# A change to a kernel

A Trainium2 kernel in raw Bass. Each change is traced through the code before it is run; then its result is given, and at the end why.

## The inputs

From the reference program:

~~~python
kernel_name = 'mk_conv_seq_d1_conv_nhwc96_fe286c'
_drawn_inputs = setup_inputs
def setup_inputs(seed: int = 0):
    np.random.seed(seed)
    _w = jnp.asarray
    def _rec_inputs():
        import jax
        import jax.numpy as jnp
        _gk = jax.random.key(seed)
        x = -9.26e-05 + 0.9999 * jax.random.normal(jax.random.fold_in(_gk, 1), (8, 512, 96, 96), jnp.float32)
        return x
    x = _rec_inputs()
    def _L0_conv_setup():
        import jax, jax.numpy as jnp
        import numpy as np
        B, C, H, W = (8, 512, 96, 96)
        CQ = C // 8
        NEG = jnp.float32(1e+30)
        ks = jax.random.split(jax.random.key(seed), 8)
        s = 0.05
        return {'x': jax.random.normal(ks[0], (B, C, H, W), jnp.float32), 'Wq': jax.random.normal(ks[1], (CQ, C), jnp.float32) * s, 'bq': jnp.zeros((CQ,), jnp.float32), 'Wk': jax.random.normal(ks[2], (CQ, C), jnp.float32) * s, 'bk': jnp.zeros((CQ,), jnp.float32), 'Wv': jax.random.normal(ks[3], (C, C), jnp.float32) * s, 'bv': jnp.zeros((C,), jnp.float32), 'gamma': jnp.full((1,), 0.1, jnp.float32)}
    _L0_conv_all = _L0_conv_setup()
    _L0_conv_in = {k: v for k, v in _L0_conv_all.items() if k in ('Wq', 'bq', 'Wk', 'bk', 'Wv', 'bv', 'gamma', )}
    del _L0_conv_all
    return {
        "x": x,
        "L0_conv_Wq": _L0_conv_in["Wq"],
        "L0_conv_bq": _L0_conv_in["bq"],
        "L0_conv_Wk": _L0_conv_in["Wk"],
        "L0_conv_bk": _L0_conv_in["bk"],
        "L0_conv_Wv": _L0_conv_in["Wv"],
        "L0_conv_bv": _L0_conv_in["bv"],
        "L0_conv_gamma": _L0_conv_in["gamma"],
    }
def setup_inputs(seed=0):
    import zlib
    import numpy as np
    out = dict(_drawn_inputs(seed))
    spreads = {'L0_conv_bq': (0.0, 0.321), 'L0_conv_bk': (0.0, 0.8), 'L0_conv_bv': (0.0, 0.8)}
    factors = {}
    for name, (base, spread) in spreads.items():
        noise = np.random.default_rng([zlib.crc32(name.encode()), seed]).standard_normal(out[name].shape)
        drawn = base * np.exp(spread * noise) if base else spread * noise
        out[name] = jnp.asarray(drawn.astype(out[name].dtype))
    for name, factor in factors.items():
        out[name] = (out[name] * factor).astype(out[name].dtype)
    return out
~~~

## The kernel

This version passes the check below. Parts that the changes do not touch are left out, as marked.

~~~python
from contextlib import ExitStack
import concourse.bass as bass
from concourse import mybir
ALU = mybir.AluOpType
ACT = mybir.ActivationFunctionType
AX_X = mybir.AxisListType.X
AX_XY = mybir.AxisListType.XY
F32 = mybir.dt.float32
F32R = mybir.dt.float32r
P = 128
N = 96
POS = N * N
ROWS = 4
CP = ROWS * N
CHUNKS = N // ROWS
ERING = 4
PRING = 3
PRING_C = 4
PIECE = 2
PIECES = N // PIECE
CRING = 6
RRING = 3
CBANKS = 4
RBANKS = 4
BLOCK = 32
BLOCKS = N // BLOCK
A_FIRST, A_LAST = 6, 17
B_FIRST, B_LAST = 18, 22
B_EACH = 5
def a_chunks(n):
    return [2 * (n - A_FIRST), 2 * (n - A_FIRST) + 1] if A_FIRST <= n <= A_LAST else []
def b_groups(n):
    first = (n - B_FIRST) * B_EACH
    return list(range(first, min(first + B_EACH, CHUNKS))) if B_FIRST <= n <= B_LAST else []
def out_slot(n):
    return n % (CHUNKS - 1)
def criss_cross_attention(nc, x, x_col, x_row, wqk_t, wv_t, bqk, bv, gamma, out):
    B = x.shape[0]
    C = wv_t.shape[0]
    CT = C // P
    CQ = wqk_t.shape[1] // 2
    assert x.shape[1] == CHUNKS and x.shape[2] == P and x.shape[3] == CT * CP and 2 * CQ == P
    HALVES = 2
    halves = [slice(h * CT // HALVES, (h + 1) * CT // HALVES) for h in range(HALVES)]
    SLOT = CT * CP
    e_dram = nc.dram_tensor("e_scratch", (2, B, CHUNKS, BLOCKS, N, ROWS * BLOCK), F32, kind="Internal").ap()
    ctx = ExitStack()
    with ctx:
        def sb(name, shape, dt=F32, at=None):
            return (at or ctx).enter_context(nc.sbuf_tensor(name, shape, dt))
        def sem(name):
            return ctx.enter_context(nc.semaphore(name))
        with ExitStack() as s1:
            XA = sb("XA", [P, 2, CT, CP], F32, s1)
            Sx = sb("Sx", [P, 2, CT, CP], F32R, s1)
            E = sb("E", [P, ERING, CP], F32, s1)
            KQ = sb("KQ", [P, POS], F32, s1)
            Kg = sb("Kg", [P, 2, CP], F32, s1)
            st = sb("st", [P, 4, N], F32, s1)
            mx_c = sb("mx_c", [P, N], F32, s1)
            zs_c = sb("zs_c", [P, N], F32, s1)
        with ExitStack() as s2:
            sb("below_first", [P, 12, CT, CP], F32, s2)
            XA_first = sb("XA_first", [P, 2, CT, CP], F32, s2)
            Sx_first = sb("Sx_first", [P, 2, CT, CP], F32R, s2)
            raw_v = sb("raw_v", [P, CT, C], F32, s2)
            raw_qk = sb("raw_qk", [P, CT, P], F32, s2)
        Y = sb("Y", [P, CHUNKS + 1, CT, CP])
        SX_SLOTS, E_SLOT, KQ_SLOT, KG_SLOT = (2, 3), 4, 5, 11
        Wv_hi = sb("Wv_hi", [P, CT, C], F32R)
        Wv_lo = sb("Wv_lo", [P, CT, C], F32R)
        Wqk_hi = sb("Wqk_hi", [P, CT, P], F32R)
        Wqk_lo = sb("Wqk_lo", [P, CT, P], F32R)
        XT_r = sb("XT_r", [P, RRING, PIECE, C])
        with ExitStack() as s3:
            XT_c = sb("XT_c", [P, CRING - RRING, PIECE, C], F32, s3)
        Sy = sb("Sy", [P, 2, CT, CP], F32R)
        Pe = sb("Pe", [N, PRING, CP])
        Pt = sb("Pt", [P, 2, CP])
        Q = sb("Q", [P, 2, CP])
        with ExitStack() as s4:
            mx_r = sb("mx_r", [N, N], F32, s4)
            zs_r = sb("zs_r", [N, N], F32, s4)
        F = sb("F", [N, 2, BLOCKS, N])
        ident = sb("ident", [N, N])
        bqk_sb = sb("bqk_sb", [P, 1])
        gamma_sb = sb("gamma_sb", [P, 1])
        bv_sb = sb("bv_sb", [P, CT])
        bank = [ctx.enter_context(nc.psum_tensor(f"bank{i}", [P, 512], F32)) for i in range(8)]
        oc_ps, or_ps, proj_ps = (*bank[0:3], bank[5]), (bank[7], *bank[0:3]), bank[3:5]
        ec_ps, st_ps = bank[5:7], bank[7][0:N, 0:2 * N].rearrange("p (k n) -> p k n", k=2)
        f_ps = (bank[6][0:N, 0:BLOCKS * N], bank[7][0:N, 2 * N:(2 + BLOCKS) * N])
        def xa(a, m):
            return XA_first[:, m % 4 - 2, :, :] if a == 0 and m % 4 >= 2 else XA[:, m % 2, :, :]
        def sx(a, m):
            return Sx_first if a == 0 and m % 2 else Sx
        def split_halves(a):
            return halves if a else [halves[0], slice(CT // HALVES, CT - 1)]
        def qk_ps(a, m):
            return bank[3] if a == 0 and m % 2 else bank[5]
        def er_ps(a, m):
            return bank[4] if a == 0 and m % 2 else bank[6]
        def turns(a):
            return 2 if a == 0 else 1
        def mx(along):
            return mx_r[:, :] if along else mx_c[0:N, :]
        def zs(along):
            return zs_r[:, :] if along else zs_c[0:N, :]
        def weights(i):
            if i >= CHUNKS:
                return Pe[:, i % PRING, :]
            j = i % PRING_C
            return Pe[:, j, :] if j < PRING else Q[0:N, 0, :]
        def by_row(at):
            return at.rearrange("p (b r f) -> p r b f", b=BLOCKS, r=ROWS)
        def by_block(at):
            return at.rearrange("p (b r f) -> p b r f", b=BLOCKS, r=ROWS)
        def per_block(at):
            return at.rearrange("k (p q) -> k q p", q=BLOCKS).unsqueeze(2).to_broadcast((N, BLOCKS, BLOCKS, BLOCK))
        def column_piece(i):
            j = i % CRING
            return XT_r[:, j, :, :] if j < RRING else XT_c[:, j - RRING, :, :]
        wqk_in, wv_in, small_in = sem("wqk_in"), sem("wv_in"), sem("small_in")
        w_hi_made, w_lo_made, gbv_made = sem("w_hi_made"), sem("w_lo_made"), sem("gbv_made")
        ident_made, zeros_made = sem("ident_made"), sem("zeros_made")
        xt_zeroed, kg_zeroed = sem("xt_zeroed"), sem("kg_zeroed")
        xa_in = [sem(f"xa_in{j}") for j in range(2)]
        xa_first_in = [sem(f"xa_first_in{j}") for j in range(4)]
        x_hi_made, x_lo_made, x_half_used = sem("x_hi_made"), sem("x_lo_made"), sem("x_half_used")
        qk_summed, kq_evicted = sem("qk_summed"), sem("kq_evicted")
        q_gathered, k_gathered = sem("q_gathered"), sem("k_gathered")
        e_summed, e_maxed, e_shifted = sem("e_summed"), sem("e_maxed"), sem("e_shifted")
        e_exped, c_masked, z_summed = sem("e_exped"), sem("c_masked"), sem("z_summed")
        e_stored = [sem(f"e_stored{j}") for j in range(ERING)]
        st_turned, st_step, st_exped = sem("st_turned"), sem("st_step"), sem("st_exped")
        f_chooser, f_ready, f_turned, f_made = sem("f_chooser"), sem("f_ready"), sem("f_turned"), sem("f_made")
        p_in = [sem(f"p_in{j}") for j in range(PRING_C)]
        q_zeroed = sem("q_zeroed")
        p_scaled, p_turned = sem("p_scaled"), sem("p_turned")
        xtc_in = [sem(f"xtc_in{j}") for j in range(CRING)]
        xtr_in = [sem(f"xtr_in{j}") for j in range(RRING)]
        o_summed = sem("o_summed")
        c_moved_dve, c_moved_act, r_added = sem("c_moved_dve"), sem("c_moved_act"), sem("r_added")
        y_hi_made, y_lo_made, y_half_used = sem("y_hi_made"), sem("y_lo_made"), sem("y_half_used")
        proj_summed, out_made = sem("proj_summed"), sem("out_made")
        xres_in = [sem(f"xres_in{j}") for j in range(2)]
        out_stored, last_stored = [sem(f"out_stored{j}") for j in range(2)], sem("last_stored")
        by_dma = (*xa_in, *xa_first_in, *e_stored, *p_in, *xtc_in, *xtr_in, *xres_in, *out_stored, last_stored)
# ... lines 149 to 152 left out
        START = {**{s: 16 for s in by_dma}, **{s: 8 for s in (*by_pe, *by_act, *by_dve, *by_pool)}}
        def past(s, n):
            return n + START[s]
        def e_no(a, i):
            return a * (2 * CHUNKS) + i + 1
        def p_no(b, i):
            return b * (2 * CHUNKS) + i + 1
        def p_buffer(i):
            return i % PRING if i >= CHUNKS else i % PRING_C
        def p_loads(b, i):
            if p_buffer(i) == PRING:
                return b * (CHUNKS // PRING_C) + i // PRING_C + 1
            each = CHUNKS // PRING_C + CHUNKS // PRING
            return b * each + (CHUNKS // PRING_C + (i - CHUNKS) // PRING if i >= CHUNKS else i // PRING_C) + 1
        def o_no(b, i):
            return b * (2 * N) + i + 1
# ... lines 169 to 174 left out
        def e_landed(eng, a, i):
            eng.wait_ge(e_stored[i % ERING], past(e_stored[i % ERING], 16 * (a * (2 * CHUNKS // ERING) + i // ERING + 1)))
        def batches(eng, prologue, whole, last):
            prologue()
            for b in range(B - 1):
# ... lines 180 to 183 left out
        def _(sp):
# ... lines 185 to 192 left out
            def load_xa_first(m):
                if m >= 4:
                    sp.wait_ge(x_lo_made, past(x_lo_made, (m - 3) * HALVES))
                    sp.wait_ge(qk_summed, past(qk_summed, m - 3))
                sp.dma_start(xa(0, m).rearrange("p t n -> p (t n)"), x[0, m, :, :]).then_inc(xa_first_in[m % 4], 16)
            def store_row_energies(a, m):
                sp.wait_ge(e_exped, past(e_exped, e_no(a, m)))
                sp.dma_start(e_dram[1, a, m, :, :, :].rearrange("b i x -> i b x"),
                             E[0:N, m % ERING, :].rearrange("p (b x) -> p b x", b=BLOCKS))\
                    .then_inc(e_stored[m % ERING], 16)
            def store_column_energies(a, g):
                sp.wait_ge(c_masked, past(c_masked, a * CHUNKS + g + 1))
                sp.dma_start(e_dram[0, a, g, :, :, :].rearrange("b i x -> i b x"),
                             E[0:N, g % ERING, :].rearrange("p (b x) -> p b x", b=BLOCKS))\
                    .then_inc(e_stored[g % ERING], 16)
            def load_p(b, i):
                along, n = i // CHUNKS, i % CHUNKS
                if i == PRING:
                    sp.wait_ge(e_summed, past(e_summed, e_no(b, 2 * CHUNKS - 1)))
                else:
                    back = PRING_C if PRING < i < CHUNKS + PRING else PRING
                    sp.wait_ge(p_turned, past(p_turned, p_no(b, i - back)))
                e_landed(sp, b, n if along else CHUNKS + n)
                sp.dma_start(weights(i), e_dram[along, b, n, :, :, :].rearrange("b (p q) x -> (b p) (q x)", q=BLOCKS))\
                    .then_inc(p_in[p_buffer(i)], 16)
            def load_xtc(b, i):
                if i < RRING:
                    sp.wait_ge(o_summed, past(o_summed, o_no(b, -1)))
                elif i < CRING:
                    sp.wait_ge(proj_summed, past(proj_summed, b * (CHUNKS * CT)))
                else:
                    sp.wait_ge(o_summed, past(o_summed, o_no(b, (i - CRING) * PIECE + PIECE - 1)))
                sp.dma_start(column_piece(i)[0:N, :, :], x_col[b, :, i * PIECE:(i + 1) * PIECE, :])\
                    .then_inc(xtc_in[i % CRING], 16)
            def load_xtr(b, i):
                if i < RRING:
                    sp.wait_ge(o_summed, past(o_summed, o_no(b, (PIECES - CRING + i) * PIECE + PIECE - 1)))
                else:
                    sp.wait_ge(o_summed, past(o_summed, o_no(b, N + (i - RRING) * PIECE + PIECE - 1)))
                sp.dma_start(XT_r[0:N, i % RRING, :, :], x_row[b, :, i * PIECE:(i + 1) * PIECE, :])\
                    .then_inc(xtr_in[i % RRING], 16)
            def load_xres(b, n):
                if n in (0, CHUNKS - 1):
                    sp.wait_ge(x_lo_made, past(x_lo_made, min(b + (1 if n == 0 else 2), B) * CHUNKS * HALVES))
                    out_landed(sp, b - 1 if n == 0 else b, CHUNKS - 1 if n == 0 else 0)
                else:
                    sp.wait_ge(y_lo_made, past(y_lo_made, (b * CHUNKS + n) * HALVES))
                sp.dma_start(Y[:, out_slot(n), :, :].rearrange("p t n -> p (t n)"), x[b, n, :, :])\
                    .then_inc(xres_in[n % 2], 16)
            def store_out(b, n):
                sp.wait_ge(out_made, past(out_made, (b * CHUNKS + n + 1) * CT))
                sp.dma_start(out[b, n, :, :], Y[:, out_slot(n), :, :].rearrange("p t n -> p (t n)"))\
                    .then_inc(out_stored[n % 2], 16)
            def store_last(b, c):
                n = CHUNKS - 1
                sp.wait_ge(out_made, past(out_made, (b * CHUNKS + n) * CT + c + 1))
                sp.dma_start(out[b, n, :, c * CP:(c + 1) * CP], Y[:, out_slot(n), c, :]).then_inc(last_stored, 16)
            def first_loads(b):
                if b:
# ... lines 252 to 255 left out
            def column_stage(b):
                load_xtc(b, RRING)
                if b:
                    store_last(b - 1, CT - 1)
                load_p(b, PRING_C)
                for i in range(RRING + 1, CRING):
                    load_xtc(b, i)
                for g in range(CHUNKS):
                    if g + PRING_C + 1 < CHUNKS + PRING:
                        load_p(b, g + PRING_C + 1)
                    elif g == CHUNKS - 1:
                        load_p(b, CHUNKS + PRING)
                    for i in (2 * g + CRING, 2 * g + CRING + 1):
                        if i < PIECES:
                            load_xtc(b, i)
                        elif i < PIECES + RRING:
                            load_xtr(b, i - PIECES)
# ... lines 273 to 315 left out
            def prologue():
                sp.dma_start(raw_qk[:, :, :], wqk_t.rearrange("(t p) n -> p t n", p=P)).then_inc(wqk_in, 16)
                load_xa_first(0)
                sp.dma_start(bqk_sb[:, :], bqk).then_inc(small_in, 16)
                sp.dma_start(gamma_sb[:, :], gamma.to_broadcast((P, 1))).then_inc(small_in, 16)
                sp.dma_start(bv_sb[:, :], bv).then_inc(small_in, 16)
                for m in range(1, 4):
                    load_xa_first(m)
                sp.dma_start(raw_v[:, :, :], wv_t.rearrange("(t p) n -> p t n", p=P)).then_inc(wv_in, 16)
                for m in range(CHUNKS):
                    if m + 4 < CHUNKS:
                        load_xa_first(m + 4)
                    elif m + 4 < CHUNKS + RRING:
                        load_xtc(0, m + 4 - CHUNKS)
                    if m:
                        store_row_energies(0, m - 1)
                store_row_energies(0, CHUNKS - 1)
                for g in range(CHUNKS):
                    store_column_energies(0, g)
                    if g == CHUNKS // 3:
                        first_loads(0)
                load_p(0, PRING)
            def whole(b):
                column_stage(b)
                row_stage(b, True)
            def last(b):
                column_stage(b)
                row_stage(b, False)
            batches(sp, prologue, whole, last)
            for n in range(CHUNKS - 3, CHUNKS):
                out_landed(sp, B - 1, n)
        @block.gpsimd
        def _(pool):
            for s in by_pool:
                pool.sem_inc(s, START[s])
            def gather_k(a, g):
                if g == 0:
                    pool.wait_ge(kq_evicted, past(kq_evicted, (a + 1) * CHUNKS))
                    pool.wait_ge(kg_zeroed, a + 1)
                pool.wait_ge(e_summed, past(e_summed, e_no(a, CHUNKS + g - 2)))
                src = KQ[0:CQ, :].rearrange("p (h w) -> p w h", w=N)[:, g * ROWS:(g + 1) * ROWS, :]
                nc.gpsimd.tensor_copy(Kg[0:CQ, g % 2, :].rearrange("p (w h) -> p w h", w=ROWS), src)\
                    .then_inc(k_gathered, 1)
            def zero_kg(a, before=True):
                if before:
                    out_landed(pool, a - 1, KG_SLOT)
                    pool.wait_ge(p_scaled, past(p_scaled, p_no(a - 1, CHUNKS + B_FIRST + 3)))
                nc.gpsimd.memset(Kg[CQ:P, :, :], 0.0).then_inc(kg_zeroed, 1)
                pool.wait_ge(kg_zeroed, a + 1)
            def mask(a, g):
                pool.wait_ge(e_exped, past(e_exped, e_no(a, CHUNKS + g)))
                at = by_block(E[0:N, g % ERING, :])
                nc.gpsimd.affine_select(out=at, in_=at, compare_op=ALU.not_equal, fill=0.0, base=0,
                                        pattern=[[-BLOCK, BLOCKS], [0, ROWS], [-1, BLOCK]], channel_multiplier=1)\
                    .then_inc(c_masked, 1)
            def scale(b, i):
                along, n = i // CHUNKS, i % CHUNKS
                if n == 0:
                    pool.wait_ge(f_made, past(f_made, b * 2 + along + 1))
                pool.wait_ge(p_in[p_buffer(i)], past(p_in[p_buffer(i)], 16 * p_loads(b, i)))
                f = F[:, along, :, n * ROWS:(n + 1) * ROWS].unsqueeze(3).to_broadcast((N, BLOCKS, ROWS, BLOCK))
                at = by_block(weights(i))
                nc.gpsimd.tensor_tensor(at, at, f, ALU.mult).then_inc(p_scaled, 1)
            def zero_xt(b):
                pool.wait_ge(proj_summed, past(proj_summed, b * (CHUNKS * CT)))
                nc.gpsimd.memset(XT_c[N:P, :, :, :], 0.0).then_inc(xt_zeroed, 1)
            def column_stage(b):
                for i in range(PRING):
                    scale(b, i)
                zero_xt(b)
                for g in range(CHUNKS):
                    scale(b, g + PRING)
            def zero_q(b):
                pool.wait_ge(p_turned, past(p_turned, p_no(b, CHUNKS - 1)))
                pool.wait_ge(p_scaled, past(p_scaled, p_no(b, CHUNKS + 3)))
                nc.gpsimd.memset(Q[CQ:P, 0, :], 0.0).then_inc(q_zeroed, 1)
                pool.wait_ge(q_zeroed, b + 1)
            def row_stage(b, more):
                scale(b, CHUNKS + 3)
                if more:
                    zero_q(b)
                for n in range(CHUNKS):
                    b_now = b_groups(n) if more else []
                    if b_now and b_now[0] == 0:
                        zero_kg(b + 1)
                        gather_k(b + 1, 0)
                        gather_k(b + 1, 1)
                    for g in b_now[:3]:
                        if g + 2 < CHUNKS:
                            gather_k(b + 1, g + 2)
                        mask(b + 1, g)
                    if n + 4 < CHUNKS:
                        scale(b, CHUNKS + n + 4)
                    for g in b_now[3:]:
                        if g + 2 < CHUNKS:
                            gather_k(b + 1, g + 2)
                        mask(b + 1, g)
            def prologue():
                nc.gpsimd.memset(ident[:, :], 0.0).then_inc(ident_made, 1)
                pool.wait_ge(ident_made, 1)
                nc.gpsimd.affine_select(out=ident[:, :], in_=ident[:, :], compare_op=ALU.not_equal, fill=1.0,
                                        base=0, pattern=[[-1, N]], channel_multiplier=1).then_inc(ident_made, 1)
                pool.wait_ge(ident_made, 2)
                nc.gpsimd.memset(Q[CQ:P, :, :], 0.0).then_inc(zeros_made, 1)
                pool.wait_ge(zeros_made, 1)
                nc.gpsimd.memset(Pt[N:P, :, :], 0.0).then_inc(zeros_made, 1)
                nc.gpsimd.memset(XT_r[N:P, :, :, :], 0.0).then_inc(zeros_made, 1)
                pool.wait_ge(zeros_made, 3)
                zero_kg(0, before=False)
                gather_k(0, 0)
                gather_k(0, 1)
                for g in range(CHUNKS):
                    if g + 2 < CHUNKS:
                        gather_k(0, g + 2)
                    mask(0, g)
            def whole(b):
                column_stage(b)
                row_stage(b, True)
            def last(b):
                column_stage(b)
                row_stage(b, False)
            batches(pool, prologue, whole, last)
        @block.scalar
        def _(act):
# ... lines 440 to 464 left out
            def exponentials(a, i):
                act.wait_ge(e_shifted, past(e_shifted, e_no(a, i)))
                at = E[0:N, i % ERING, :]
                nc.scalar.activation(at, at, ACT.Exp).then_inc(e_exped, 1)
            def gather_q(a, g):
                if g == 0:
# ... lines 471 to 475 left out
            def move_column(b, i):
                act.wait_ge(o_summed, past(o_summed, o_no(b, i)))
                to = Y[:, 1:, :, :].rearrange("p n t (r w) -> p t n r w", w=N)[:, :, :, :, i]
                nc.scalar.activation(to, oc_ps[i % CBANKS][:, 0:CT * N].rearrange("p (t n r) -> p t n r", t=CT, r=ROWS),
                                     ACT.Copy).then_inc(c_moved_act, 1)
            def round_y(b, n):
                act.wait_ge(r_added, past(r_added, b * N + (n + 1) * ROWS))
                if n == 0:
                    act.wait_ge(o_summed, past(o_summed, o_no(b, N - 1)))
                for h, cts in enumerate(halves):
                    if h == 0:
                        act.wait_ge(y_half_used, past(y_half_used, b * CHUNKS + n))
                    else:
                        act.wait_ge(proj_summed, past(proj_summed, (b * CHUNKS + n) * CT))
                    nc.scalar.activation(Sy[:, 0, cts, :], Y[:, n + 1, cts, :], ACT.Copy).then_inc(y_hi_made, 1)
            def choose_factors(a):
                act.wait_ge(e_summed, past(e_summed, e_no(a, 2 * CHUNKS - 1)))
                nc.scalar.activation(Kg[0:N, 0, 0:BLOCKS * N].rearrange("k (q b p) -> k q b p", q=BLOCKS, b=BLOCKS),
                                     per_block(ident[:, :]), ACT.Copy).then_inc(f_chooser, 1)
            def factors(a):
                act.wait_ge(st_step, a * 7 + 3)
                nc.scalar.activation(st[0:N, 1:3, :], st[0:N, 1:3, :], ACT.Exp).then_inc(st_exped, 1)
            def column_stage(b):
                for j in range(2):
                    out_landed(act, b - 1, CHUNKS - 3 + j)
                act.wait_ge(y_lo_made, past(y_lo_made, b * CHUNKS * HALVES))
                for i in range(ERING):
                    e_landed(act, b, 2 * CHUNKS - ERING + i)
                act.wait_ge(f_made, past(f_made, b * 2 + 2))
                for g in range(CHUNKS):
                    move_column(b, g * ROWS + 1)
                    move_column(b, g * ROWS + 3)
            def row_stage(b, more):
                round_y(b, 0)
                for n in range(CHUNKS):
                    a_now = a_chunks(n) if more else []
                    b_now = b_groups(n) if more else []
                    if a_now:
                        evict_kq(b + 1, a_now[0])
                        round_x(b + 1, a_now[1])
                        exponentials(b + 1, a_now[0])
                        evict_kq(b + 1, a_now[1])
                    if more and n + 1 == A_FIRST:
                        round_x(b + 1, 0)
                    if a_now and a_now[1] + 1 < CHUNKS:
                        round_x(b + 1, a_now[1] + 1)
                    if b_now and b_now[0] == 0:
                        gather_q(b + 1, 0)
                        gather_q(b + 1, 1)
                    for g in b_now[:3]:
                        if g + 2 < CHUNKS:
                            gather_q(b + 1, g + 2)
                        exponentials(b + 1, CHUNKS + g)
                    if n + 1 < CHUNKS:
                        round_y(b, n + 1)
                    if a_now:
                        exponentials(b + 1, a_now[1])
                    for g in b_now[3:]:
                        if g + 2 < CHUNKS:
                            gather_q(b + 1, g + 2)
                        exponentials(b + 1, CHUNKS + g)
                if more:
                    choose_factors(b + 1)
                    factors(b + 1)
            def prologue():
                act.wait_ge(wqk_in, 16)
                nc.scalar.activation(Wqk_hi[:, :, :], raw_qk[:, :, :], ACT.Copy).then_inc(w_hi_made, 1)
                round_x(0, 0)
                round_x(0, 1)
                act.wait_ge(small_in, 48)
                for m in range(CHUNKS):
                    evict_kq(0, m, before=False)
                    if m + 2 < CHUNKS:
                        round_x(0, m + 2)
                    if m:
                        exponentials(0, m - 1)
                exponentials(0, CHUNKS - 1)
                gather_q(0, 0)
                gather_q(0, 1)
                for g in range(CHUNKS):
                    if g + 2 < CHUNKS:
                        gather_q(0, g + 2)
                    exponentials(0, CHUNKS + g)
                act.wait_ge(ident_made, 2)
                choose_factors(0)
                factors(0)
            def whole(b):
                column_stage(b)
                row_stage(b, True)
            def last(b):
                column_stage(b)
                row_stage(b, False)
            batches(act, prologue, whole, last)
        @block.vector
        def _(dve):
# ... lines 571 to 581 left out
            def shift(a, i, before=True):
# ... lines 583 to 587 left out
                if i == CHUNKS and before:
                    out_landed(dve, a - 1, KG_SLOT)
                nc.vector.tensor_reduce(m, ps, AX_X, ALU.max).then_inc(e_maxed, 1)
                if i == 0 and before:
                    out_landed(dve, a - 1, E_SLOT)
# ... lines 593 to 605 left out
            def factors(a, before=True):
                dve.wait_ge(st_turned, a + 1)
                dve.wait_ge(e_maxed, past(e_maxed, e_no(a, 2 * CHUNKS - 1)))
                if before:
                    out_landed(dve, a - 1, KG_SLOT)
                nc.vector.tensor_tensor(st[0:N, 0, :], st_ps[:, 0, :], mx(0), ALU.max).then_inc(st_step, 1)
                dve.wait_ge(st_step, a * 7 + 1)
                nc.vector.tensor_tensor(st[0:N, 1, :], mx(0), st[0:N, 0, :], ALU.subtract).then_inc(st_step, 1)
                nc.vector.tensor_tensor(st[0:N, 2, :], st_ps[:, 0, :], st[0:N, 0, :], ALU.subtract).then_inc(st_step, 1)
            def factors_of_columns(a):
                steps = a * 7
                dve.wait_ge(st_exped, a + 1)
                nc.vector.tensor_tensor(st[0:N, 3, :], st_ps[:, 1, :], st[0:N, 2, :], ALU.mult).then_inc(st_step, 1)
                dve.wait_ge(z_summed, past(z_summed, e_no(a, 2 * CHUNKS - 1)))
                nc.vector.tensor_tensor(st[0:N, 0, :], st[0:N, 1, :], zs(0), ALU.mult).then_inc(st_step, 1)
                dve.wait_ge(st_step, steps + 5)
                nc.vector.tensor_tensor(st[0:N, 0, :], st[0:N, 0, :], st[0:N, 3, :], ALU.add).then_inc(st_step, 1)
                nc.vector.tensor_scalar(st[0:N, 1:3, :], st[0:N, 1:3, :], gamma_sb[0:N, 0:1], None, ALU.mult)
                dve.wait_ge(st_step, steps + 6)
                nc.vector.reciprocal(st[0:N, 3, :], st[0:N, 0, :]).then_inc(st_step, 1)
                dve.wait_ge(st_step, steps + 7)
                nc.vector.tensor_tensor(st[0:N, 1, :], st[0:N, 1, :], st[0:N, 3, :], ALU.mult).then_inc(f_ready, 1)
            def factors_of_rows(a):
                nc.vector.tensor_tensor(
                    Kg[0:N, 1, 0:BLOCKS * N].rearrange("k (q b p) -> k q b p", q=BLOCKS, b=BLOCKS),
                    per_block(st[0:N, 2, :]), per_block(st[0:N, 3, :]), ALU.mult).then_inc(f_ready, 1)
            def take_factors(a, along):
                dve.wait_ge(f_turned, a * 2 + along + 1)
                dve.wait_ge(p_scaled, past(p_scaled, p_no(a, -1)))
                nc.vector.tensor_copy(F[:, along, :, :], f_ps[along].rearrange("p (q n) -> p q n", q=BLOCKS))\
                    .then_inc(f_made, 1)
            def turn(b, i):
                dve.wait_ge(p_scaled, past(p_scaled, p_no(b, i)))
                dve.wait_ge(o_summed, past(o_summed, o_no(b, (i - 2) * ROWS + ROWS - 1)))
                nc.vector.transpose(Pt[0:N, i % 2, :].rearrange("j (r p q) -> j q r p", r=ROWS, q=BLOCKS),
                                    by_block(weights(i))).then_inc(p_turned, 1)
            def move_column(b, i):
                dve.wait_ge(o_summed, past(o_summed, o_no(b, i)))
                to = Y[:, 1:, :, :].rearrange("p n t (r w) -> p t n r w", w=N)[:, :, :, :, i]
                nc.vector.tensor_copy(to, oc_ps[i % CBANKS][:, 0:CT * N].rearrange("p (t n r) -> p t n r", t=CT, r=ROWS))\
                    .then_inc(c_moved_dve, 1)
            def add_row(b, n, r):
                i = n * ROWS + r
                dve.wait_ge(o_summed, past(o_summed, o_no(b, N + i)))
                at = Y[:, n + 1, :, r * N:(r + 1) * N]
                nc.vector.tensor_tensor(at, or_ps[i % RBANKS][:, 0:CT * N].rearrange("p (t n) -> p t n", t=CT), at,
                                        ALU.add).then_inc(r_added, 1)
            def finish(b, n, c):
                dve.wait_ge(proj_summed, past(proj_summed, (b * CHUNKS + n) * CT + c + 1))
                if c == 0:
                    j = n % 2
                    dve.wait_ge(xres_in[j], past(xres_in[j], 16 * (b * (CHUNKS // 2) + n // 2 + 1)))
                at = Y[:, out_slot(n), c, :]
                nc.vector.scalar_tensor_tensor(at, proj_ps[c % 2][:, 0:CP], bv_sb[:, c:c + 1], at,
                                               op0=ALU.add, op1=ALU.add).then_inc(out_made, 1)
            def column_stage(b):
                take_factors(b, 1)
                for j in range(2):
                    out_landed(dve, b - 1, CHUNKS - 3 + j)
                for i in range(ERING):
                    e_landed(dve, b, 2 * CHUNKS - ERING + i)
                for g in range(CHUNKS):
                    turn(b, g + 1)
                    move_column(b, g * ROWS)
                    move_column(b, g * ROWS + 2)
# ... lines 671 to 745 left out
            def prologue():
                dve.wait_ge(w_hi_made, 1)
                nc.vector.tensor_tensor(Wqk_lo[:, :, :], raw_qk[:, :, :], Wqk_hi[:, :, :].bitcast(F32),
                                        ALU.subtract).then_inc(w_lo_made, 1)
                low_x(0, 0)
                low_x(0, 1)
                for m in range(CHUNKS):
                    if m + 2 < CHUNKS:
                        low_x(0, m + 2)
                    shift(0, m, before=False)
                    if m:
                        sum_z(0, m - 1)
                sum_z(0, CHUNKS - 1)
                dve.wait_ge(wv_in, 16)
                nc.vector.tensor_copy(Wv_hi[:, :, :], raw_v[:, :, :]).then_inc(w_hi_made, 1)
                dve.wait_ge(w_hi_made, 2)
                nc.vector.tensor_tensor(Wv_lo[:, :, :], raw_v[:, :, :], Wv_hi[:, :, :].bitcast(F32), ALU.subtract)\
                    .then_inc(w_lo_made, 1)
                dve.wait_ge(small_in, 48)
                nc.vector.tensor_scalar(bv_sb[:, :], bv_sb[:, :], gamma_sb[:, 0:1], None, ALU.mult)\
                    .then_inc(gbv_made, 1)
                dve.wait_ge(gbv_made, 1)
                for g in range(CHUNKS):
                    shift(0, CHUNKS + g, before=False)
                    if g:
                        sum_z(0, CHUNKS + g - 1)
                sum_z(0, 2 * CHUNKS - 1)
                factors(0, before=False)
                factors_of_columns(0)
                factors_of_rows(0)
                take_factors(0, 0)
                turn(0, 0)
            def whole(b):
                column_stage(b)
                row_stage(b, True)
            def last(b):
                column_stage(b)
                row_stage(b, False)
            batches(dve, prologue, whole, last)
        @block.tensor
        def _(pe):
            for s in by_pe:
                pe.sem_inc(s, START[s])
            def project_kq(a, m):
                ps = qk_ps(a, m)
                pe.wait_ge(kq_evicted, past(kq_evicted, a * CHUNKS + m + 1 - turns(a)))
                if m == 0:
                    pe.wait_ge(f_made, past(f_made, a * 2))
                for ct in range(CT):
                    if ct % (CT // HALVES) == 0:
                        pe.wait_ge(x_lo_made, past(x_lo_made, (a * CHUNKS + m) * HALVES + ct // (CT // HALVES) + 1))
                    if a == 0 and ct == CT - 1:
                        last = nc.tensor.matmul(ps[:, 0:CP], raw_qk[:, ct, :], xa(a, m)[:, ct, :], start=False, stop=True)
                        continue
                    for n, (w, lo) in enumerate(((Wqk_hi, 0), (Wqk_hi, 1), (Wqk_lo, 0))):
                        last = nc.tensor.matmul(ps[:, 0:CP], w[:, ct, :], sx(a, m)[:, lo, ct, :],
                                                start=(ct == 0 and n == 0), stop=(ct == CT - 1 and n == 2))
                    if ct == CT // HALVES - 1:
                        last.then_inc(x_half_used, 1)
                last.then_inc(qk_summed, 1)
            def row_energies(a, m):
                pe.wait_ge(kq_evicted, past(kq_evicted, a * CHUNKS + m + 1))
# ... lines 808 to 810 left out
                for r in range(ROWS):
                    last = nc.tensor.matmul(er_ps(a, m)[0:N, r * N:(r + 1) * N], Q[:, m % 2, r * N:(r + 1) * N],
                                            KQ[:, m * CP + r * N:m * CP + (r + 1) * N], start=True, stop=True)
                last.then_inc(e_summed, 1)
            def column_energies(a, g):
                pe.wait_ge(q_gathered, past(q_gathered, a * CHUNKS + g + 1))
                pe.wait_ge(k_gathered, past(k_gathered, a * CHUNKS + g + 1))
                pe.wait_ge(e_shifted, past(e_shifted, e_no(a, CHUNKS + g - 2)))
                for r in range(ROWS):
                    last = nc.tensor.matmul(ec_ps[g % 2][0:N, r * N:(r + 1) * N], Q[:, g % 2, r * N:(r + 1) * N],
                                            Kg[:, g % 2, r * N:(r + 1) * N], start=True, stop=True)
                last.then_inc(e_summed, 1)
            def turn_stats(a):
                pe.wait_ge(z_summed, past(z_summed, e_no(a, CHUNKS - 1)))
                pe.wait_ge(r_added, past(r_added, a * N))
                nc.tensor.transpose(st_ps[:, 0, :], mx(1), ident[:, :])
                nc.tensor.transpose(st_ps[:, 1, :], zs(1), ident[:, :]).then_inc(st_turned, 1)
            def turn_factors(a, along):
                pe.wait_ge(f_ready, a * 2 + along + 1)
                if not along:
                    pe.wait_ge(f_chooser, a + 1)
                for q in range(BLOCKS):
                    last = nc.tensor.matmul(f_ps[along][:, q * N:(q + 1) * N], Kg[0:N, along, q * N:(q + 1) * N],
                                            ident[:, :] if along else st[0:N, 1, :], start=True, stop=True)
                last.then_inc(f_turned, 1)
            def attend_column(b, g, r):
                i = g * ROWS + r
                j, u = i // PIECE, i % PIECE
                if r == 0:
                    pe.wait_ge(p_turned, past(p_turned, p_no(b, g)))
                if u == 0:
                    pe.wait_ge(xtc_in[j % CRING],
                               past(xtc_in[j % CRING], 16 * (b * (PIECES // CRING) + j // CRING + 1)))
                moved = c_moved_act if r % 2 else c_moved_dve
                pe.wait_ge(moved, past(moved, b * (N // 2) + (i - CBANKS) // 2 + 1))
                for ct in range(CT):
                    last = nc.tensor.matmul(oc_ps[i % CBANKS][:, ct * N:(ct + 1) * N],
                                            column_piece(j)[:, u, ct * P:(ct + 1) * P], Pt[:, g % 2, r * N:(r + 1) * N],
                                            start=True, stop=True)
                last.then_inc(o_summed, 1)
            def attend_row(b, n, r):
                i = n * ROWS + r
                j, u = i // PIECE, i % PIECE
                if r == 0:
                    pe.wait_ge(p_turned, past(p_turned, p_no(b, CHUNKS + n)))
                if u == 0:
                    pe.wait_ge(xtr_in[j % RRING],
                               past(xtr_in[j % RRING], 16 * (b * (PIECES // RRING) + j // RRING + 1)))
                if i == 0:
# ... lines 860 to 865 left out
                for ct in range(CT):
                    last = nc.tensor.matmul(or_ps[i % RBANKS][:, ct * N:(ct + 1) * N],
                                            XT_r[:, j % RRING, u, ct * P:(ct + 1) * P],
                                            Pt[:, n % 2, r * N:(r + 1) * N], start=True, stop=True)
                last.then_inc(o_summed, 1)
            def project(b, n, c):
                pe.wait_ge(out_made, past(out_made, (b * CHUNKS + n) * CT + c - 1))
                at = slice(c * P, (c + 1) * P)
                for ct in range(CT):
                    if c == 0 and ct % (CT // HALVES) == 0:
                        pe.wait_ge(y_lo_made, past(y_lo_made, (b * CHUNKS + n) * HALVES + ct // (CT // HALVES) + 1))
                    for k, (w, lo) in enumerate(((Wv_hi, 0), (Wv_hi, 1), (Wv_lo, 0))):
                        last = nc.tensor.matmul(proj_ps[c % 2][:, 0:CP], w[:, ct, at], Sy[:, lo, ct, :],
                                                start=(ct == 0 and k == 0), stop=(ct == CT - 1 and k == 2))
                    if c == CT - 1 and ct == CT // HALVES - 1:
                        last.then_inc(y_half_used, 1)
                last.then_inc(proj_summed, 1)
            def column_stage(b):
                pe.wait_ge(r_added, past(r_added, b * N))
                for g in range(CHUNKS):
                    for r in range(ROWS):
                        if g * ROWS + r == RRING * PIECE:
                            pe.wait_ge(xt_zeroed, b + 1)
                        attend_column(b, g, r)
            def row_stage(b, more):
                for n in range(2):
                    for r in range(ROWS):
                        attend_row(b, n, r)
                for n in range(CHUNKS):
                    a_now = a_chunks(n) if more else []
                    b_now = b_groups(n) if more else []
                    turn_now = more and n == CHUNKS - 1
                    if a_now:
                        project_kq(b + 1, a_now[0])
                    project(b, n, 0)
                    if a_now:
                        row_energies(b + 1, a_now[0])
                    if b_now:
                        column_energies(b + 1, b_now[0])
                    if more and n == CHUNKS - 2:
                        turn_stats(b + 1)
                    project(b, n, 1)
                    if a_now:
                        project_kq(b + 1, a_now[1])
                    if b_now:
                        column_energies(b + 1, b_now[1])
                    project(b, n, 2)
                    if a_now:
                        row_energies(b + 1, a_now[1])
                    if b_now:
                        column_energies(b + 1, b_now[2])
                    if turn_now:
                        turn_factors(b + 1, 0)
                    project(b, n, 3)
                    if turn_now:
                        turn_factors(b + 1, 1)
                    if n + 2 < CHUNKS:
                        attend_row(b, n + 2, 0)
                        attend_row(b, n + 2, 1)
                    if b_now:
                        column_energies(b + 1, b_now[3])
                    if n + 2 < CHUNKS:
                        attend_row(b, n + 2, 2)
                        attend_row(b, n + 2, 3)
                    for g in b_now[4:]:
                        column_energies(b + 1, g)
            def prologue():
                pe.wait_ge(w_lo_made, 1)
                project_kq(0, 0)
                pe.wait_ge(zeros_made, 3)
                for m in range(CHUNKS):
                    if m + 1 < CHUNKS:
                        project_kq(0, m + 1)
                    row_energies(0, m)
                for g in range(CHUNKS):
                    column_energies(0, g)
                pe.wait_ge(w_lo_made, 2)
                pe.wait_ge(ident_made, 2)
                turn_stats(0)
                turn_factors(0, 0)
                turn_factors(0, 1)
            def whole(b):
                column_stage(b)
                row_stage(b, True)
            def last(b):
                column_stage(b)
                row_stage(b, False)
            batches(pe, prologue, whole, last)
def kernel(**inputs):
    import numpy as np
# ... lines 956 to 959 left out
    B, C, H, W = x.shape
# ... lines 961 to 972 left out
    args = [nc.dram_tensor(f"in_{k}", a.shape, F32, kind="ExternalInput").ap() for k, a in arrays.items()]
    out = nc.dram_tensor("out", arrays["x"].shape, F32, kind="ExternalOutput").ap()
# ... lines 975 to 979 left out
~~~

## The check

Each version is built for the chip and then run in the instruction-level simulator with its race detector on. The run must end, and the outputs must be finite and agree with the reference within bounds. A version can fail by a data race, a semaphore race, a deadlock, NaN or inf, wrong values, a read of memory that it has not written, or a refusal by the build. The simulator fills memory that was never written with NaN and refuses most reads of bytes that still belong to an earlier tile.

## Change 1, to the kernel above

~~~diff
--- before.py
+++ after.py
@@ -24,6 +24,7 @@
 RBANKS = 4
 BLOCK = 32
 BLOCKS = N // BLOCK
+COPIES = P // BLOCK
 A_FIRST, A_LAST = 6, 17
 B_FIRST, B_LAST = 18, 22
 B_EACH = 5
@@ -75,13 +76,13 @@
         with ExitStack() as s3:
             XT_c = sb("XT_c", [P, CRING - RRING, PIECE, C], F32, s3)
         Sy = sb("Sy", [P, 2, CT, CP], F32R)
-        Pe = sb("Pe", [N, PRING, CP])
+        Pe = sb("Pe", [P, PRING, CP])
         Pt = sb("Pt", [P, 2, CP])
         Q = sb("Q", [P, 2, CP])
         with ExitStack() as s4:
             mx_r = sb("mx_r", [N, N], F32, s4)
             zs_r = sb("zs_r", [N, N], F32, s4)
-        F = sb("F", [N, 2, BLOCKS, N])
+        F = sb("F", [P, 2, BLOCKS, N])
         ident = sb("ident", [N, N])
         bqk_sb = sb("bqk_sb", [P, 1])
         gamma_sb = sb("gamma_sb", [P, 1])
@@ -89,7 +90,7 @@
         bank = [ctx.enter_context(nc.psum_tensor(f"bank{i}", [P, 512], F32)) for i in range(8)]
         oc_ps, or_ps, proj_ps = (*bank[0:3], bank[5]), (bank[7], *bank[0:3]), bank[3:5]
         ec_ps, st_ps = bank[5:7], bank[7][0:N, 0:2 * N].rearrange("p (k n) -> p k n", k=2)
-        f_ps = (bank[6][0:N, 0:BLOCKS * N], bank[7][0:N, 2 * N:(2 + BLOCKS) * N])
+        f_ps = (bank[6][:, 0:BLOCKS * N], bank[7][:, 2 * N:(2 + BLOCKS) * N])
         def xa(a, m):
             return XA_first[:, m % 4 - 2, :, :] if a == 0 and m % 4 >= 2 else XA[:, m % 2, :, :]
         def sx(a, m):
@@ -110,13 +111,17 @@
             if i >= CHUNKS:
                 return Pe[:, i % PRING, :]
             j = i % PRING_C
-            return Pe[:, j, :] if j < PRING else Q[0:N, 0, :]
+            return Pe[:, j, :] if j < PRING else Q[:, 0, :]
+        def keys(i):
+            return slice(0, N) if p_buffer(i) % 2 else slice(BLOCK, P)
+        def no_keys(i):
+            return slice(N, P) if p_buffer(i) % 2 else slice(0, BLOCK)
         def by_row(at):
             return at.rearrange("p (b r f) -> p r b f", b=BLOCKS, r=ROWS)
         def by_block(at):
             return at.rearrange("p (b r f) -> p b r f", b=BLOCKS, r=ROWS)
         def per_block(at):
-            return at.rearrange("k (p q) -> k q p", q=BLOCKS).unsqueeze(2).to_broadcast((N, BLOCKS, BLOCKS, BLOCK))
+            return at.rearrange("k (p q) -> k q p", q=BLOCKS).unsqueeze(2).to_broadcast((N, BLOCKS, COPIES, BLOCK))
         def column_piece(i):
             j = i % CRING
             return XT_r[:, j, :, :] if j < RRING else XT_c[:, j - RRING, :, :]
@@ -213,7 +218,7 @@
                     back = PRING_C if PRING < i < CHUNKS + PRING else PRING
                     sp.wait_ge(p_turned, past(p_turned, p_no(b, i - back)))
                 e_landed(sp, b, n if along else CHUNKS + n)
-                sp.dma_start(weights(i), e_dram[along, b, n, :, :, :].rearrange("b (p q) x -> (b p) (q x)", q=BLOCKS))\
+                sp.dma_start(weights(i)[keys(i), :], e_dram[along, b, n, :, :, :].rearrange("b (p q) x -> (b p) (q x)", q=BLOCKS))\
                     .then_inc(p_in[p_buffer(i)], 16)
             def load_xtc(b, i):
                 if i < RRING:
@@ -222,14 +227,14 @@
                     sp.wait_ge(proj_summed, past(proj_summed, b * (CHUNKS * CT)))
                 else:
                     sp.wait_ge(o_summed, past(o_summed, o_no(b, (i - CRING) * PIECE + PIECE - 1)))
-                sp.dma_start(column_piece(i)[0:N, :, :], x_col[b, :, i * PIECE:(i + 1) * PIECE, :])\
+                sp.dma_start(column_piece(i)[keys(i * PIECE // ROWS), :, :], x_col[b, :, i * PIECE:(i + 1) * PIECE, :])\
                     .then_inc(xtc_in[i % CRING], 16)
             def load_xtr(b, i):
                 if i < RRING:
                     sp.wait_ge(o_summed, past(o_summed, o_no(b, (PIECES - CRING + i) * PIECE + PIECE - 1)))
                 else:
                     sp.wait_ge(o_summed, past(o_summed, o_no(b, N + (i - RRING) * PIECE + PIECE - 1)))
-                sp.dma_start(XT_r[0:N, i % RRING, :, :], x_row[b, :, i * PIECE:(i + 1) * PIECE, :])\
+                sp.dma_start(XT_r[keys(CHUNKS + i * PIECE // ROWS), i % RRING, :, :], x_row[b, :, i * PIECE:(i + 1) * PIECE, :])\
                     .then_inc(xtr_in[i % RRING], 16)
             def load_xres(b, n):
                 if n in (0, CHUNKS - 1):
@@ -323,6 +328,8 @@
                     load_xa_first(m)
                 sp.dma_start(raw_v[:, :, :], wv_t.rearrange("(t p) n -> p t n", p=P)).then_inc(wv_in, 16)
                 for m in range(CHUNKS):
+                    if m + 4 == CHUNKS:
+                        sp.wait_ge(zeros_made, 3)
                     if m + 4 < CHUNKS:
                         load_xa_first(m + 4)
                     elif m + 4 < CHUNKS + RRING:
@@ -373,12 +380,16 @@
                 if n == 0:
                     pool.wait_ge(f_made, past(f_made, b * 2 + along + 1))
                 pool.wait_ge(p_in[p_buffer(i)], past(p_in[p_buffer(i)], 16 * p_loads(b, i)))
-                f = F[:, along, :, n * ROWS:(n + 1) * ROWS].unsqueeze(3).to_broadcast((N, BLOCKS, ROWS, BLOCK))
+                f = F[:, along, :, n * ROWS:(n + 1) * ROWS].unsqueeze(3).to_broadcast((P, BLOCKS, ROWS, BLOCK))
                 at = by_block(weights(i))
                 nc.gpsimd.tensor_tensor(at, at, f, ALU.mult).then_inc(p_scaled, 1)
             def zero_xt(b):
                 pool.wait_ge(proj_summed, past(proj_summed, b * (CHUNKS * CT)))
-                nc.gpsimd.memset(XT_c[N:P, :, :, :], 0.0).then_inc(xt_zeroed, 1)
+                pool.wait_ge(p_scaled, past(p_scaled, p_no(b, PRING - 1)))
+                for k, i in enumerate(range(RRING, CRING)):
+                    zeroed = b * (CRING - RRING) + k + 1
+                    nc.gpsimd.memset(column_piece(i)[no_keys(i * PIECE // ROWS), :, :], 0.0).then_inc(xt_zeroed, 1)
+                    pool.wait_ge(xt_zeroed, zeroed)
             def column_stage(b):
                 for i in range(PRING):
                     scale(b, i)
@@ -418,8 +429,9 @@
                 pool.wait_ge(ident_made, 2)
                 nc.gpsimd.memset(Q[CQ:P, :, :], 0.0).then_inc(zeros_made, 1)
                 pool.wait_ge(zeros_made, 1)
-                nc.gpsimd.memset(Pt[N:P, :, :], 0.0).then_inc(zeros_made, 1)
-                nc.gpsimd.memset(XT_r[N:P, :, :, :], 0.0).then_inc(zeros_made, 1)
+                nc.gpsimd.memset(Pe[:, :, :], 0.0).then_inc(zeros_made, 1)
+                pool.wait_ge(zeros_made, 2)
+                nc.gpsimd.memset(XT_r[:, :, :, :], 0.0).then_inc(zeros_made, 1)
                 pool.wait_ge(zeros_made, 3)
                 zero_kg(0, before=False)
                 gather_k(0, 0)
@@ -490,7 +502,7 @@
                     nc.scalar.activation(Sy[:, 0, cts, :], Y[:, n + 1, cts, :], ACT.Copy).then_inc(y_hi_made, 1)
             def choose_factors(a):
                 act.wait_ge(e_summed, past(e_summed, e_no(a, 2 * CHUNKS - 1)))
-                nc.scalar.activation(Kg[0:N, 0, 0:BLOCKS * N].rearrange("k (q b p) -> k q b p", q=BLOCKS, b=BLOCKS),
+                nc.scalar.activation(Kg[0:N, 0, :].rearrange("k (q b p) -> k q b p", q=BLOCKS, b=COPIES),
                                      per_block(ident[:, :]), ACT.Copy).then_inc(f_chooser, 1)
             def factors(a):
                 act.wait_ge(st_step, a * 7 + 3)
@@ -627,7 +639,7 @@
                 nc.vector.tensor_tensor(st[0:N, 1, :], st[0:N, 1, :], st[0:N, 3, :], ALU.mult).then_inc(f_ready, 1)
             def factors_of_rows(a):
                 nc.vector.tensor_tensor(
-                    Kg[0:N, 1, 0:BLOCKS * N].rearrange("k (q b p) -> k q b p", q=BLOCKS, b=BLOCKS),
+                    Kg[0:N, 1, :].rearrange("k (q b p) -> k q b p", q=BLOCKS, b=COPIES),
                     per_block(st[0:N, 2, :]), per_block(st[0:N, 3, :]), ALU.mult).then_inc(f_ready, 1)
             def take_factors(a, along):
                 dve.wait_ge(f_turned, a * 2 + along + 1)
@@ -637,7 +649,7 @@
             def turn(b, i):
                 dve.wait_ge(p_scaled, past(p_scaled, p_no(b, i)))
                 dve.wait_ge(o_summed, past(o_summed, o_no(b, (i - 2) * ROWS + ROWS - 1)))
-                nc.vector.transpose(Pt[0:N, i % 2, :].rearrange("j (r p q) -> j q r p", r=ROWS, q=BLOCKS),
+                nc.vector.transpose(Pt[:, i % 2, :].rearrange("j (r p q) -> j q r p", r=ROWS, q=BLOCKS),
                                     by_block(weights(i))).then_inc(p_turned, 1)
             def move_column(b, i):
                 dve.wait_ge(o_summed, past(o_summed, o_no(b, i)))
@@ -830,7 +842,7 @@
                 if not along:
                     pe.wait_ge(f_chooser, a + 1)
                 for q in range(BLOCKS):
-                    last = nc.tensor.matmul(f_ps[along][:, q * N:(q + 1) * N], Kg[0:N, along, q * N:(q + 1) * N],
+                    last = nc.tensor.matmul(f_ps[along][:, q * N:(q + 1) * N], Kg[0:N, along, q * P:(q + 1) * P],
                                             ident[:, :] if along else st[0:N, 1, :], start=True, stop=True)
                 last.then_inc(f_turned, 1)
             def attend_column(b, g, r):
@@ -885,7 +897,7 @@
                 for g in range(CHUNKS):
                     for r in range(ROWS):
                         if g * ROWS + r == RRING * PIECE:
-                            pe.wait_ge(xt_zeroed, b + 1)
+                            pe.wait_ge(xt_zeroed, (b + 1) * (CRING - RRING))
                         attend_column(b, g, r)
             def row_stage(b, more):
                 for n in range(2):
@@ -932,7 +944,7 @@
             def prologue():
                 pe.wait_ge(w_lo_made, 1)
                 project_kq(0, 0)
-                pe.wait_ge(zeros_made, 3)
+                pe.wait_ge(zeros_made, 1)
                 for m in range(CHUNKS):
                     if m + 1 < CHUNKS:
                         project_kq(0, m + 1)
~~~

### Trace

1. The diff in order, without judgement:
   - `COPIES = 4`.
   - `Pe` and `F` go from 96 to 128 partitions.
   - `f_ps` takes all partitions of banks 6 and 7.
   - `weights` returns 128 rows, `Q[:, 0, :]` included.
   - New `keys`/`no_keys` choose rows 0:96 / 96:128 for odd buffers and 32:128 / 0:32 for even ones.
   - `per_block` broadcasts to 4 copies.
   - `load_p`, `load_xtc` and `load_xtr` write to `keys(...)`.
   - SP gains `wait_ge(zeros_made, 3)` at m = 20.
   - `scale` covers 128 rows.
   - `zero_xt` does three memsets, with waits on `p_scaled` and `xt_zeroed`.
   - The prologue memsets all of `Pe` and `XT_r`, and no longer `Pt`.
   - Both chooser writes fill `Kg[0:N, k, :]`.
   - `turn` writes 128 rows.
   - `turn_factors` slices by `P`.
   - PE waits `xt_zeroed` at 3(b+1), and `zeros_made` at 1.

2. Space and names. An SBUF tensor reserves its bytes on every partition, so `Pe` (4608 B) and `F` (2304 B) do not grow. `p_buffer` is defined later in the same function, before any call of `keys`. `weights(i)[keys(i), :]` slices a 2-D access pattern and `column_piece(i)[..., :, :]` a 3-D one. Engine operands start at 0 or 96, and start 32 occurs only in DMAs.

3. Does the key placement of X match that of the weights? Column chunk g uses `p_buffer` g % 4. Pieces 2g and 2g+1 pass `i * PIECE // ROWS` = g for both (pieces 2, 3 give 1; pieces 46, 47 give 23). Rows use 24+n on both sides: n=0 gives buffer 0 (32:128), n=1 gives buffer 1 (0:96), n=23 gives 47 % 3 = 2 (32:128). They match. The 32x32 blocks of `turn` keep each key block in its own 32 rows, so a key at row 32+k of the weights DMA ends at row 32+k of `Pt`, as in X.

4. Are the unused rows of the weights really zero? Pe0 and Pe2 always have even buffer numbers, in both stages, and Pe1 is always odd, so the unused rows never move. They start at zero from `memset(Pe[:, :, :], 0.0)`; `scale` multiplies them in place by F, and zero stays zero if F is finite. Buffer 3 is `Q[:, 0, :]`, odd, with unused rows 96:128. These are zero from `memset(Q[CQ:P, :, :])`, and from `zero_q` for later batches.

5. Is F written and right on rows 96:128? The matmul takes lhsT `Kg[0:N, along, q*128:(q+1)*128]`, so M = 128, and q = 2 ends at 384 = CP. `Kg[0:N, k, :]` splits into 3·4·32 = 384, which equals the shape of `per_block`. Output row b·32+p holds the factor of query 3p+q for all four b. That value does not depend on b, so it suits both placements. `take_factors` copies all 128 rows. Bank 7 runs to column 192+288 = 480, inside 512.

6. Do the wider writes collide? On bank 7, `turn_stats` waits `r_added` for all rows of the batch before, so no `or_ps[0]` data is pending when `turn_factors` writes. The `st_ps` reads end before `f_ready`. On bank 6 the printed users touch rows 0:96, and the extra quadrant has no other user in printed lines. Bits cleared by `start=True` do no harm, since every group there is one matmul. `Kg[.., 0, 288:384]` is written by ACT after `e_summed` of the last energies, so PE has read it. Slot 1 is written by DVE after `e_maxed` of the last chunk, behind the same PE reads. Both stay inside Kg at 67584 to 70656, within Y slot 11.

7. The prologue memset of `XT_r` now covers rows that DMAs load. `load_xtc(0, 0)` is issued at m = 20, directly after `sp.wait_ge(zeros_made, 3)`. The increments are chained: Q, wait 1, Pe, wait 2, XT_r, wait 3. The loads into Pe in the prologue come later on SP, so they are ordered too. Pool depends on nothing from SP before these, so no cycle forms. PE's lowered wait of 1 covers Q, the only one of the three memsets that the energies read. Its XT_r reads follow `xtc_in`, hence the SP wait. `Pt` is written over 128 rows by `turn` before each read, guarded by `p_turned`.

8. `XT_c` shares its 12288 bytes with `Sy`. Pieces 3, 4, 5 have g = 1, 2, 2, so the memsets go to rows 96:128, 0:32, 0:32 and their loads to the complements. Together each slot is complete. Suspicion: piece 9 (g = 4, rows 32:128) loads over the zeroed rows 96:128 of slot 3. Its load waits `o_summed` for column 7. Column 6 on PE first waits `xt_zeroed` ≥ 3(b+1), and matmuls complete in program order, so the memset has ended. Pieces 10 and 11 (g = 5, rows 0:96) wait for columns 9 and 11, later still. The memset follows `proj_summed` of the previous batch, so the reads of `Sy` are over.

9. Counts of `xt_zeroed`: batch 0 gives 1, 2, 3 and batch 7 gives 22, 23, 24, each waited by Pool before the next. PE waits 3 and 24. The old code used it without START, and the new waits do likewise. The added `p_scaled` wait, for `p_no(b, 2)`, is met by the three scales just issued, so Pool cannot block itself.

10. Stale X rows. When a slot changes placement, 32 rows keep older X data. Those rows are finite: XT_r was wholly zeroed and XT_c was wholly filled. They meet zero rows of `Pt`, and contribute zero.

11. Reuse of Pe and Q now includes the unused rows. `scale(i)` waits `p_in`, whose load waited `p_turned` of the buffer's previous chunk: 4 back in columns (24 waits for 20, both Pe0) and 3 back in rows (27 waits for 24). For Q, `load_p(b, 3)` waits for all energies, so PE reads of rows 96:128 are over. `zero_q` follows `p_turned` of chunk 23, the last in Q. F's old rows are protected by `p_scaled` of `p_no(a, -1)`. `mx_r`/`zs_r` share bytes with `F[:, 0]` only, on rows 0:96, and the rows stage reads `F[:, 1]`.

12. Left-out lines (`row_stage` of SP and DVE, `first_loads`, the middle of `attend_row`) cannot be checked. Of the accesses printed, the riskiest is the piece 9 load over zeroed rows, closed by `pe.wait_ge(xt_zeroed, (b + 1) * (CRING - RRING))` ahead of column 6. No fault was found, so the forecast is a pass.

Verdict before the run: it passes the check (chance of passing: 88 in 100).

### Result

The version passed the check. It also gave the right result on a Trainium2 chip.

## Why change 1 passed

A near version read memory that it had not written, or went out of bounds:

~~~text
RuntimeError: Attempt to read data for sbuf tensor XT_c (id: 25) accessed memory that's potentially conflicting with
  - Sy (line 51, 
~~~

From that version to this one:

~~~diff
--- before.py
+++ after.py
@@ -115,4 +115,6 @@
         def keys(i):
             return slice(0, N) if p_buffer(i) % 2 else slice(BLOCK, P)
+        def no_keys(i):
+            return slice(N, P) if p_buffer(i) % 2 else slice(0, BLOCK)
         def by_row(at):
             return at.rearrange("p (b r f) -> p r b f", b=BLOCKS, r=ROWS)
@@ -127,5 +129,5 @@
         w_hi_made, w_lo_made, gbv_made = sem("w_hi_made"), sem("w_lo_made"), sem("gbv_made")
         ident_made, zeros_made = sem("ident_made"), sem("zeros_made")
-        kg_zeroed = sem("kg_zeroed")
+        xt_zeroed, kg_zeroed = sem("xt_zeroed"), sem("kg_zeroed")
         xa_in = [sem(f"xa_in{j}") for j in range(2)]
         xa_first_in = [sem(f"xa_first_in{j}") for j in range(4)]
@@ -328,5 +330,5 @@
                 for m in range(CHUNKS):
                     if m + 4 == CHUNKS:
-                        sp.wait_ge(zeros_made, 4)
+                        sp.wait_ge(zeros_made, 3)
                     if m + 4 < CHUNKS:
                         load_xa_first(m + 4)
@@ -382,7 +384,15 @@
                 at = by_block(weights(i))
                 nc.gpsimd.tensor_tensor(at, at, f, ALU.mult).then_inc(p_scaled, 1)
+            def zero_xt(b):
+                pool.wait_ge(proj_summed, past(proj_summed, b * (CHUNKS * CT)))
+                pool.wait_ge(p_scaled, past(p_scaled, p_no(b, PRING - 1)))
+                for k, i in enumerate(range(RRING, CRING)):
+                    zeroed = b * (CRING - RRING) + k + 1
+                    nc.gpsimd.memset(column_piece(i)[no_keys(i * PIECE // ROWS), :, :], 0.0).then_inc(xt_zeroed, 1)
+                    pool.wait_ge(xt_zeroed, zeroed)
             def column_stage(b):
                 for i in range(PRING):
                     scale(b, i)
+                zero_xt(b)
                 for g in range(CHUNKS):
                     scale(b, g + PRING)
@@ -424,6 +434,4 @@
                 nc.gpsimd.memset(XT_r[:, :, :, :], 0.0).then_inc(zeros_made, 1)
                 pool.wait_ge(zeros_made, 3)
-                nc.gpsimd.memset(XT_c[:, :, :, :], 0.0).then_inc(zeros_made, 1)
-                pool.wait_ge(zeros_made, 4)
                 zero_kg(0, before=False)
                 gather_k(0, 0)
@@ -889,4 +897,6 @@
                 for g in range(CHUNKS):
                     for r in range(ROWS):
+                        if g * ROWS + r == RRING * PIECE:
+                            pe.wait_ge(xt_zeroed, (b + 1) * (CRING - RRING))
                         attend_column(b, g, r)
             def row_stage(b, more):
~~~

The riskiest place is the unused 32 rows of `XT_c`. `with ExitStack() as s3:` frees it before `Sy` is allocated, and both take 12288 bytes per partition, so they share bytes. Row stages write `Sy` on all 128 partitions. The next column stage loads only `keys(...)`, 96 rows, while `attend_column` reads all 128 of `column_piece(j)`.

The near version zeroed `XT_c` once, in the prologue, and had no `zero_xt`. The message reports a read of `XT_c` conflicting with `Sy`. The read is likely the matmul of column 6 in batch 1, on piece 3, rows 96:128. The deciding rule is the stated one that bytes of an earlier tile may not be read.

This version runs `zero_xt(b)` in every batch, after `proj_summed` of the batch before. Pieces 3, 4 and 5 have g = 1, 2, 2, so the memsets cover rows 96:128, 0:32 and 0:32, the complements of their loads. `pe.wait_ge(xt_zeroed, (b + 1) * (CRING - RRING))` holds column 6 until all three are done. Piece 9 loads over rows 96:128 only after column 7, so it cannot meet the memset.

On a chip the near version's stale `Sy` rows would meet zero rows of `Pt`, likely without harm while finite; not run.

The trace in hindsight. The forecast was right. Step 8 decided it: it found that `XT_c` shares 12288 bytes with `Sy`, paired each memset with its load, and ordered piece 9's load behind column 7. Steps 4 and 10 supply the zero weights that make stale X rows harmless. No step that bears on the verdict is false. One sentence of step 3 is wrong in its wording: a row of the weights DMA, `(b p)`, holds query index p of key block b, as step 5 says, and not a key; only after the 32x32 transposes of `turn` does row 32+k of `Pt` hold key k, and the placement of each key block is as step 3 concludes. Step 2's starts of 0 or 96 hold for the engine operands that the diff changes; the unchanged memsets of `Q[CQ:P, ...]` and `Kg[CQ:P, ...]` start at 64. The result agrees with the counts in step 9 and the 128-row factors in steps 5 and 6. Step 7's order for the first Pe loads rested partly on the left-out `first_loads`, and step 12 names some other unseen parts.

To carry over. When loads shrink to a changing subset of rows in a buffer that shares bytes with another tensor, check that every row the matmul reads is rewritten each time the buffer is taken back, and that the consumer waits for those writes.
